# Two-dimensional Fourier mixer with per-head complex MLP, softshrink and residual

A Trainium2 kernel in raw Bass, and a series of changes to it. Each change is traced through the code, then its result is given.

The kernel works through 32 units, one head of 96 channels of one image each, with `tile[s]` holding the input of every second unit. For a unit PE multiplies by DFT tables (`stage_a`, `stage_b`), applies the two complex layers (`stage_c`, `stage_d`), merges the spectrum rows 0 and 64 (`merge_real`) and transforms back (`stage_e`, `stage_f`). Scalar and Vector move results from the eight PSUM banks into `spec`, `xr`, `xi`, `o_r`, `o_i` and `u`, Vector adds the result onto `tile[s]`, and Pool negates two weight slices and duplicates the real rows of `spec`. The Sync queue loads inputs and weights, and the Scalar queue stores the finished tile. Counting semaphores, whose awaited values grow with the unit number except at start-up, order all engines and DMAs.

## The reference

~~~python
import numpy as np
import jax
import jax.numpy as jnp
def _softmax(x, axis=-1):
    return jax.nn.softmax(x, axis=axis)
def _gelu(x):
    return jax.nn.gelu(x, approximate=True)
def _silu(x):
    return jax.nn.silu(x)
def _sigmoid(x):
    return jax.nn.sigmoid(x)
def _layernorm(x, axis=-1, eps=1e-5):
    m = jnp.mean(x, axis=axis, keepdims=True)
    v = jnp.var(x, axis=axis, keepdims=True)
    return (x - m) / jnp.sqrt(v + eps)
def _scatter_add(tgt, idx, src, axis=0):
    return tgt.at[idx].add(src)
def _segment_sum(src, seg, n):
    return jax.ops.segment_sum(src, seg, n)
kernel_name = 'mk_conv_seq_d1_conv_nhwc768_a02469'
def setup_inputs(seed: int = 0):
    np.random.seed(seed)
    _w = jnp.asarray
    def _rec_inputs():
        import jax
        import jax.numpy as jnp
        _gk = jax.random.key(seed)
        x = -4.65e-05 + 0.9999 * jax.random.normal(jax.random.fold_in(_gk, 1), (4, 128, 128, 768), jnp.float32)
        return x
    x = _rec_inputs()
    def _L0_conv_setup():
        import jax, jax.numpy as jnp
        import numpy as np
        NUM_HEADS = 8
        HIDDEN_SIZE = 768
        BLOCK = HIDDEN_SIZE // NUM_HEADS
        FACTOR = 1
        LAMBDA = 0.01
        FRACTION = 1.0
        SCALE = 0.02
        def softshrink(x, lambd):
            return jnp.where(x > lambd, x - lambd, jnp.where(x < -lambd, x + lambd, jnp.zeros_like(x)))
        key = jax.random.key(seed)
        k = jax.random.split(key, 5)
        B, H, W = (4, 128, 128)
        x = jax.random.normal(k[0], (B, H, W, HIDDEN_SIZE), dtype=jnp.float32)
        w1 = SCALE * jax.random.normal(k[1], (2, NUM_HEADS, BLOCK, BLOCK * FACTOR), dtype=jnp.float32)
        b1 = SCALE * jax.random.normal(k[2], (2, NUM_HEADS, BLOCK * FACTOR), dtype=jnp.float32)
        w2 = SCALE * jax.random.normal(k[3], (2, NUM_HEADS, BLOCK * FACTOR, BLOCK), dtype=jnp.float32)
        b2 = SCALE * jax.random.normal(k[4], (2, NUM_HEADS, BLOCK), dtype=jnp.float32)
        return {'x': x, 'w1': w1, 'b1': b1, 'w2': w2, 'b2': b2}
    _L0_conv_all = _L0_conv_setup()
    _L0_conv_in = {k: v for k, v in _L0_conv_all.items() if k in ('w1', 'b1', 'w2', 'b2', )}
    del _L0_conv_all
    return {
        "x": x,
        "L0_conv_w1": _L0_conv_in["w1"],
        "L0_conv_b1": _L0_conv_in["b1"],
        "L0_conv_w2": _L0_conv_in["w2"],
        "L0_conv_b2": _L0_conv_in["b2"],
    }
def reference(x, L0_conv_w1, L0_conv_b1, L0_conv_w2, L0_conv_b2):
    import jax
    import jax.numpy as jnp
    def _L0_conv_ref(x, w1, b1, w2, b2):
        import jax, jax.numpy as jnp
        import numpy as np
        NUM_HEADS = 8
        HIDDEN_SIZE = 768
        BLOCK = HIDDEN_SIZE // NUM_HEADS
        FACTOR = 1
        LAMBDA = 0.01
        FRACTION = 1.0
        SCALE = 0.02
        def softshrink(x, lambd):
            return jnp.where(x > lambd, x - lambd, jnp.where(x < -lambd, x + lambd, jnp.zeros_like(x)))
        bias = x
        dtype = x.dtype
        xf32 = x.astype(jnp.float32)
        B, H, W, C = x.shape
        xs = jnp.fft.rfft2(xf32, axes=(1, 2))
        Wm = W // 2 + 1
        xs = xs.reshape(B, H, Wm, NUM_HEADS, BLOCK)
        total_modes = H // 2 + 1
        kept = int(total_modes * FRACTION)
        lo, hi = (total_modes - kept, min(total_modes + kept, H))
        wk = min(kept, Wm)
        xr = jnp.real(xs[:, lo:hi, :wk])
        xi = jnp.imag(xs[:, lo:hi, :wk])
        o1r = jax.nn.relu(jnp.einsum('bxyhi,hio->bxyho', xr, w1[0]) - jnp.einsum('bxyhi,hio->bxyho', xi, w1[1]) + b1[0])
        o1i = jax.nn.relu(jnp.einsum('bxyhi,hio->bxyho', xi, w1[0]) + jnp.einsum('bxyhi,hio->bxyho', xr, w1[1]) + b1[1])
        o2r = jnp.einsum('bxyho,hoi->bxyhi', o1r, w2[0]) - jnp.einsum('bxyho,hoi->bxyhi', o1i, w2[1]) + b2[0]
        o2i = jnp.einsum('bxyho,hoi->bxyhi', o1i, w2[0]) + jnp.einsum('bxyho,hoi->bxyhi', o1r, w2[1]) + b2[1]
        zr = jnp.zeros((B, H, Wm, NUM_HEADS, BLOCK), dtype=jnp.float32).at[:, lo:hi, :wk].set(o2r)
        zi = jnp.zeros((B, H, Wm, NUM_HEADS, BLOCK), dtype=jnp.float32).at[:, lo:hi, :wk].set(o2i)
        out_c = softshrink(zr, LAMBDA) + 1j * softshrink(zi, LAMBDA)
        out_c = out_c.reshape(B, H, Wm, C)
        out = jnp.fft.irfft2(out_c, s=(H, W), axes=(1, 2))
        return out.astype(dtype) + bias
    def _gn(v, G=32, eps=1e-5):
        B_, H_, W_, C_ = v.shape
        g = v.reshape(B_, H_, W_, G, C_ // G)
        m = jnp.mean(g, axis=(1, 2, 4), keepdims=True)
        s = jnp.var(g, axis=(1, 2, 4), keepdims=True)
        return ((g - m) / jnp.sqrt(s + eps)).reshape(v.shape)
    def _ln_c(v, eps=1e-6):
        m = jnp.mean(v, axis=-1, keepdims=True)
        s = jnp.var(v, axis=-1, keepdims=True)
        return (v - m) / jnp.sqrt(s + eps)
    def _ln_t(v, eps=1e-5):
        m = jnp.mean(v, axis=-1, keepdims=True)
        s = jnp.var(v, axis=-1, keepdims=True)
        return (v - m) / jnp.sqrt(s + eps)
    def _to_tokens(v):
        B_, H_, W_, C_ = v.shape
        return v.reshape(B_, H_ * W_, C_)
    def _from_tokens(t, like):
        return t.reshape(like.shape)
    x = _L0_conv_ref(x, L0_conv_w1, L0_conv_b1, L0_conv_w2, L0_conv_b2)
    return x
_drawn_inputs = setup_inputs
def setup_inputs(seed=0):
    import zlib
    import numpy as np
    out = dict(_drawn_inputs(seed))
    spreads = {}
    factors = {'L0_conv_b1': 200.0, 'L0_conv_b2': 200.0}
    for name, (base, spread) in spreads.items():
        noise = np.random.default_rng([zlib.crc32(name.encode()), seed]).standard_normal(out[name].shape)
        drawn = base * np.exp(spread * noise) if base else spread * noise
        out[name] = jnp.asarray(drawn.astype(out[name].dtype))
    for name, factor in factors.items():
        out[name] = (out[name] * factor).astype(out[name].dtype)
    return out
~~~

## The kernel

This version passes the check below.

~~~python
import concourse.bass as bass
from concourse import mybir
from contextlib import ExitStack
def fourier_mixer_kernel(nc, x, w1, b1, w2, b2, f_w, f_h, g_h, g_w, mirror, turn, out):
    F32 = mybir.dt.float32
    ALU = mybir.AluOpType
    ACT = mybir.ActivationFunctionType
    IMAGES, H, W, CHANNELS = x.shape
    HEADS, C = w1.shape[1], w1.shape[2]
    P = 128
    assert H == W == P
    HALF = P // 2
    LAMBDA = 0.01
    NCOS, NSIN = HALF + 1, HALF - 1
    GC = 4
    GROUPS = C // GC
    A_BANKS = 4
    CK = 4
    CHUNKS = [[0, HALF]] + [list(range(k, min(k + CK, HALF))) for k in range(1, HALF, CK)]
    NCH = len(CHUNKS)
    DK = 2
    MERGED = 1
    BANKS_OF = [[(0, 0, DK)]]
    for ks in CHUNKS[1:]:
        BANKS_OF.append([(1 + sum(map(len, BANKS_OF)) + i, k, min(DK, len(ks) - k))
                         for i, k in enumerate(range(0, len(ks), DK))])
    NB = 1 + sum(map(len, BANKS_OF))
    assert NB % 2 == 0
    LOADS = 4
    HL = H // LOADS
    PAIRS = HEADS // 2
    with ExitStack() as ctx:
        def sb(name, shape, dt=F32):
            return ctx.enter_context(nc.sbuf_tensor(name, shape, dt))
        def sem(name):
            return ctx.enter_context(nc.semaphore(name))
        tile = [sb(f"tile{s}", [P, H, C]) for s in range(2)]
        spec = sb("spec", [P, P + HALF, C])
        real_z = sb("real_z", [P, 2, 2, C])
        xr = [sb(f"xr{i}", [C, CK, P]) for i in range(2)]
        xi = [sb(f"xi{i}", [C, CK, P]) for i in range(2)]
        o_r = [sb(f"o_r{i}", [C + 1, CK, P]) for i in range(2)]
        o_i = [sb(f"o_i{i}", [C, CK, P]) for i in range(2)]
        above = [sb(f"above{i}", [P, 2, DK * C]) for i in range(2)]
        u = [sb(f"u{i}", [P, GC, H]) for i in range(2)]
        w1t = [sb(f"w1t{s}", [C, 3, C]) for s in range(2)]
        w2a = [sb(f"w2a{s}", [C + 1, 2, C]) for s in range(2)]
        w2b = [sb(f"w2b{s}", [C, 2, C]) for s in range(2)]
        b1t = [sb(f"b1t{s}", [C, 2]) for s in range(2)]
        fw = sb("fw", [P, P])
        fh = sb("fh", [P, P])
        gh = sb("gh", [P, P])
        gw = sb("gw", [P, P])
        mir = sb("mir", [P, 3, P])
        sgn = sb("sgn", [P, 2])
        low = sb("low", [P, 1])
        minus = sb("minus", [C, C])
        ones = sb("ones", [P, DK + 1, C])
        bank = [ctx.enter_context(nc.psum_tensor(f"bank{i}", [P, 512], F32)) for i in range(8)]
        b_bank = bank[0:4]
        c_bank = bank[4:6]
        d_bank = bank[6:8]
        consts_in = sem("consts_in")
        set_once = sem("set_once")
        bias_rows_set = sem("bias_rows_set")
        x_loaded = [sem(f"x_loaded{s}") for s in range(2)]
        x_stored = [sem(f"x_stored{s}") for s in range(2)]
        w_loaded = [sem(f"w_loaded{s}") for s in range(2)]
        w_ready = [sem(f"w_ready{s}") for s in range(2)]
        a_done = sem("a_done")
        y_ready = sem("y_ready")
        b_done = sem("b_done")
        b_copied = sem("b_copied")
        x_ready = sem("x_ready")
        c_done = sem("c_done")
        o_ready = sem("o_ready")
        d_done = sem("d_done")
        above_ready = sem("above_ready")
        z_ready = sem("z_ready")
        z_doubled = sem("z_doubled")
        e_done = sem("e_done")
        e_copied = sem("e_copied")
        u_ready = sem("u_ready")
        f_done = sem("f_done")
        added = sem("added")
        x_v = x.rearrange("b h w (g s c) -> b g s w h c", s=2, c=C)
        out_v = out.rearrange("b h w (g s c) -> b g s w h c", s=2, c=C)
        w1_v = w1.rearrange("r (g s) i o -> g s i r o", s=2)
        b1_v = b1.rearrange("r (g s) o -> g s o r", s=2)
        w2_v = w2.rearrange("r (g s) i o -> g s r i o", s=2)
        b2_v = b2.rearrange("r (g s) (a o) -> g s a r o", s=2, a=1)
        W_DMAS = 6
        block = ctx.enter_context(nc.Block())
        @block.sync
        def _(sp):
            for dst, src in ((fw, f_w), (fh, f_h), (gh, g_h), (gw, g_w), (mir, mirror), (sgn, turn)):
                sp.dma_start(dst[:], src).then_inc(consts_in, 16)
            with sp.Fori(0, IMAGES) as b:
                with sp.Fori(0, PAIRS) as g:
                    t = b * PAIRS + g
                    for s in range(2):
                        sp.wait_ge(x_stored[s], t * (16 * LOADS))
                        for q in range(LOADS):
                            sp.dma_start(tile[s][:, q * HL:(q + 1) * HL, :],
                                         x_v[b, g, s, :, q * HL:(q + 1) * HL, :]).then_inc(x_loaded[s], 16)
                        sp.dma_start(w1t[s][:, 0:2, :], w1_v[g, s]).then_inc(w_loaded[s], 16)
                        sp.dma_start(b1t[s][:], b1_v[g, s], allow_slow_non_contiguous=True).then_inc(w_loaded[s], 16)
                        for r in range(2):
                            sp.dma_start(w2a[s][0:C, r, :], w2_v[g, s, r]).then_inc(w_loaded[s], 16)
                        sp.dma_start(w2b[s][:, 1, :], w2_v[g, s, 0]).then_inc(w_loaded[s], 16)
                        sp.dma_start(w2a[s][C:C + 1, :, :], b2_v[g, s]).then_inc(w_loaded[s], 16)
        @block.gpsimd
        def _(pool):
            nc.gpsimd.memset(low[:], -LAMBDA)
            nc.gpsimd.memset(minus[:], -1.0)
            nc.gpsimd.memset(ones[:], 1.0).then_inc(set_once, 1)
            pool.wait_ge(set_once, 1)
            with pool.Fori(0, IMAGES * PAIRS) as t:
                for s in range(2):
                    pool.wait_ge(w_loaded[s], (t + 1) * (16 * W_DMAS))
                    nc.gpsimd.tensor_tensor(w1t[s][:, 2, :], w1t[s][:, 1, :], minus[:], ALU.mult)
                    nc.gpsimd.tensor_tensor(w2b[s][:, 0, :], w2a[s][0:C, 1, :], minus[:],
                                            ALU.mult).then_inc(w_ready[s], 1)
                    for k in range(1, NCH):
                        for j, k0, m in BANKS_OF[k]:
                            ky = CHUNKS[k][k0]
                            if j == MERGED + 1:
                                ky, m = 0, m + 1
                            pool.wait_ge(z_ready, (t * 2 + s) * NB + (j + 1))
                            real = spec[:, ky:ky + m, :]
                            last = nc.gpsimd.tensor_tensor(spec[:, P + ky:P + ky + m, :], real,
                                                           ones[:, 0:m, :], ALU.mult)
                    last.then_inc(z_doubled, 1)
        @block.tensor
        def _(pe):
            def stage_a(n, s):
                for g in range(GROUPS):
                    if g >= A_BANKS:
                        pe.wait_ge(y_ready, n * GROUPS + (g - A_BANKS + 1))
                    for c in range(GC):
                        last = nc.tensor.matmul(b_bank[g % A_BANKS][:, c * P:(c + 1) * P],
                                                tile[s][:, :, g * GC + c], fw[:], start=True, stop=True)
                    last.then_inc(a_done, 1)
            def stage_b(n, s, k):
                if k == 0:
                    pe.wait_ge(y_ready, (n + 1) * GROUPS)
                if k >= 2:
                    pe.wait_ge(x_ready, n * NCH + (k - 1))
                re, im = b_bank[2 * (k % 2)], b_bank[2 * (k % 2) + 1]
                for i, ky in enumerate(CHUNKS[k]):
                    last = nc.tensor.matmul(re[0:C, i * P:(i + 1) * P], spec[:, ky, :], fh[:],
                                            start=True, stop=True)
                    if k:
                        last = nc.tensor.matmul(im[0:C, i * P:(i + 1) * P], spec[:, HALF + ky, :], fh[:],
                                                start=True, stop=True)
                last.then_inc(b_done, 1)
            def stage_c(n, s, k):
                pe.wait_ge(x_ready, n * NCH + (k + 1))
                if k:
                    pe.wait_ge(o_ready, n * NCH + k)
                m = len(CHUNKS[k])
                r, i = xr[k % 2][:, 0:m, :], xi[k % 2][:, 0:m, :]
                W1 = w1t[s]
                for o, (a, b) in zip(c_bank, (((0, r), (2, i)), ((0, i), (1, r)))):
                    nc.tensor.matmul(o[0:C, 0:m * P], W1[:, a[0], :], a[1], start=True, stop=False)
                    last = nc.tensor.matmul(o[0:C, 0:m * P], W1[:, b[0], :], b[1], start=False, stop=True)
                last.then_inc(c_done, 1)
            def stage_d(n, s, k):
                pe.wait_ge(o_ready, n * NCH + (k + 1))
                for j, k0, m in BANKS_OF[k]:
                    if j >= 2:
                        pe.wait_ge(z_ready, n * NB + (j - 1))
                    else:
                        pe.wait_ge(added, n * GROUPS)
                    o = d_bank[j % 2][:, 0:2 * m * C].rearrange("p (r k c) -> p k r c", r=2, c=C)
                    for i in range(m):
                        nc.tensor.matmul(o[:, i], o_r[k % 2][:, k0 + i, :], w2a[s][:], start=True, stop=False)
                        last = nc.tensor.matmul(o[:, i], o_i[k % 2][:, k0 + i, :], w2b[s][:],
                                                start=False, stop=True)
                    last.then_inc(d_done, 1)
            def merge_real(n):
                pe.wait_ge(z_ready, n * NB + 1)
                o = d_bank[MERGED % 2]
                pe.wait_ge(added, n * GROUPS)
                even, odd, minus_odd = mir[:, 0, :], mir[:, 1, :], mir[:, 2, :]
                nc.tensor.matmul(o[:, 0:C], even, real_z[:, 0, 0, :], start=True, stop=False)
                nc.tensor.matmul(o[:, 0:C], minus_odd, real_z[:, 1, 1, :], start=False, stop=True)
                nc.tensor.matmul(o[:, C:2 * C], even, real_z[:, 0, 1, :], start=True, stop=False)
                nc.tensor.matmul(o[:, C:2 * C], odd, real_z[:, 1, 0, :], start=False,
                                 stop=True).then_inc(d_done, 1)
            def stage_e(n, g):
                if g == 0:
                    pe.wait_ge(z_ready, (n + 1) * NB)
                    pe.wait_ge(z_doubled, n + 1)
                if g >= 2:
                    pe.wait_ge(u_ready, n * GROUPS + (g - 1))
                o = c_bank[g % 2][:, :].rearrange("p (c h) -> p c h", c=GC)
                for c in range(GC):
                    nc.tensor.matmul(o[:, c, 0:NCOS], spec[:, 0:P, g * GC + c], gh[:, 0:NCOS],
                                     start=True, stop=True)
                    last = nc.tensor.matmul(o[:, c, NCOS:P], spec[:, HALF:, g * GC + c], gh[:, NCOS:P],
                                            start=True, stop=True)
                last.then_inc(e_done, 1)
            def stage_f(n, g):
                pe.wait_ge(u_ready, n * GROUPS + (g + 1))
                if g >= 2:
                    pe.wait_ge(added, n * GROUPS + (g - 1))
                nc.tensor.matmul(d_bank[g % 2][:, :], gw[:], u[g % 2][:], start=True,
                                 stop=True).then_inc(f_done, 1)
            pe.wait_ge(consts_in, 16 * 6)
            pe.wait_ge(bias_rows_set, 1)
            with pe.Fori(0, IMAGES * PAIRS) as t:
                for s in range(2):
                    n = t * 2 + s
                    pe.wait_ge(x_loaded[s], (t + 1) * (16 * LOADS))
                    stage_a(n, s)
                    pe.wait_ge(w_ready[s], t + 1)
                    for k in range(-2, NCH):
                        if k + 2 < NCH:
                            stage_b(n, s, k + 2)
                        if 0 <= k + 1 < NCH:
                            stage_c(n, s, k + 1)
                        if k == 1:
                            merge_real(n)
                        if k >= 0:
                            stage_d(n, s, k)
                    for g in range(-2, GROUPS):
                        if g >= 0:
                            stage_f(n, g)
                        if g + 2 < GROUPS:
                            stage_e(n, g + 2)
        @block.scalar
        def _(act):
            def copy_y(n, g):
                act.wait_ge(a_done, n * GROUPS + (g + 1))
                nc.scalar.activation(spec[:, 0:P, g * GC:(g + 1) * GC].rearrange("p k c -> p c k"),
                                     b_bank[g % A_BANKS][:, :].rearrange("p (c k) -> p c k", c=GC),
                                     ACT.Copy).then_inc(y_ready, 1)
            def copy_b(n, k):
                act.wait_ge(b_done, n * NCH + (k + 1))
                m = len(CHUNKS[k])
                r, i = xr[k % 2][:, 0:m, :], xi[k % 2][:, 0:m, :]
                re, im = (b_bank[2 * (k % 2) + j][0:C, 0:m * P].rearrange("c (k m) -> c k m", k=m)
                          for j in range(2))
                nc.scalar.activation(r[:, :, 0:NCOS], re[:, :, 0:NCOS], ACT.Copy)
                if k:
                    nc.scalar.activation(i[:, :, 0:NCOS], im[:, :, 0:NCOS], ACT.Copy).then_inc(b_copied, 1)
                else:
                    nc.scalar.activation(r[:, :, NCOS:P], re[:, :, 1:HALF], ACT.Copy)
                    nc.scalar.activation(i[:, :, NCOS:P], re[:, :, NCOS:P], ACT.Copy).then_inc(b_copied, 1)
            def relu(n, s, k):
                act.wait_ge(c_done, n * NCH + (k + 1))
                m = len(CHUNKS[k])
                for j, o in enumerate((o_r, o_i)):
                    last = nc.scalar.activation(o[k % 2][0:C, 0:m, :], c_bank[j][0:C, 0:m * P], ACT.Relu,
                                                bias=b1t[s][:, j:j + 1])
                last.then_inc(o_ready, 1)
            def shrink_above(n, k):
                for j, _, m in BANKS_OF[k]:
                    act.wait_ge(d_done, n * NB + (j + 1))
                    nc.scalar.activation(above[j % 2][:, :, 0:m * C], d_bank[j % 2][:, 0:2 * m * C], ACT.Relu,
                                         bias=low[:]).then_inc(above_ready, 1)
            def copy_e(n, g):
                act.wait_ge(e_done, n * GROUPS + (g + 1))
                if g >= 2:
                    act.wait_ge(f_done, n * GROUPS + (g - 1))
                nc.scalar.activation(u[g % 2][:, :, 0:NCOS],
                                     c_bank[g % 2][:, :].rearrange("p (c h) -> p c h", c=GC)[:, :, 0:NCOS],
                                     ACT.Copy).then_inc(e_copied, 1)
            act.wait_ge(set_once, 1)
            with act.Fori(0, IMAGES) as b:
                with act.Fori(0, PAIRS) as p:
                    t = b * PAIRS + p
                    for s in range(2):
                        n = t * 2 + s
                        for g in range(GROUPS):
                            copy_y(n, g)
                        act.wait_ge(w_loaded[s], (t + 1) * (16 * W_DMAS))
                        for k in range(-2, NCH):
                            if k + 2 < NCH:
                                copy_b(n, k + 2)
                            if 0 <= k + 1 < NCH:
                                relu(n, s, k + 1)
                            if k >= 0:
                                shrink_above(n, k)
                        for g in range(GROUPS):
                            copy_e(n, g)
                        act.wait_ge(added, (n + 1) * GROUPS)
                        for q in range(LOADS):
                            act.dma_start(out_v[b, p, s, :, q * HL:(q + 1) * HL, :],
                                          tile[s][:, q * HL:(q + 1) * HL, :]).then_inc(x_stored[s], 16)
            for s in range(2):
                act.wait_ge(x_stored[s], 16 * LOADS * IMAGES * PAIRS)
        @block.vector
        def _(dve):
            def combine_b(n, k):
                dve.wait_ge(b_copied, n * NCH + (k + 1))
                m = len(CHUNKS[k])
                r, i = xr[k % 2][:, 0:m, :], xi[k % 2][:, 0:m, :]
                re, im = (b_bank[2 * (k % 2) + j][0:C, 0:m * P].rearrange("c (k m) -> c k m", k=m)
                          for j in range(2))
                plus, minus, sin = slice(1, HALF), slice(NCOS, P), slice(NCOS, P)
                if k == 0:
                    nc.vector.memset(i[:, :, 0:NCOS:HALF], 0.0)
                    nc.vector.tensor_scalar(i[:, :, plus], re[:, :, sin], -1.0, None,
                                            ALU.mult).then_inc(x_ready, 1)
                    return
                nc.vector.tensor_tensor(r[:, :, minus], r[:, :, plus], im[:, :, sin], ALU.subtract)
                nc.vector.tensor_tensor(i[:, :, minus], i[:, :, plus], re[:, :, sin], ALU.add)
                nc.vector.tensor_tensor(r[:, :, plus], r[:, :, plus], im[:, :, sin], ALU.add)
                nc.vector.tensor_tensor(i[:, :, plus], i[:, :, plus], re[:, :, sin],
                                        ALU.subtract).then_inc(x_ready, 1)
            def shrink(n, k):
                for i, (j, k0, m) in enumerate(BANKS_OF[k]):
                    dve.wait_ge(above_ready, n * (NB - 1) + (j + 1 if j == 0 else j))
                    if k == 0:
                        dst = real_z[:, :, :, :].rearrange("p r k c -> p r (k c)")
                    else:
                        ky = CHUNKS[k][k0]
                        dst = spec[:, 0:P, :].rearrange("p (r k) c -> p r (k c)", r=2)[:, :, ky * C:(ky + m) * C]
                    nc.vector.scalar_tensor_tensor(
                        dst, d_bank[j % 2][:, 0:2 * m * C].rearrange("p (r c) -> p r c", r=2), LAMBDA,
                        above[j % 2][:, :, 0:m * C], ALU.add, ALU.min).then_inc(z_ready, 1)
            def copy_merged(n):
                dve.wait_ge(d_done, n * NB + (MERGED + 1))
                nc.vector.tensor_copy(spec[:, 0:P:HALF, :],
                                      d_bank[MERGED % 2][:, 0:2 * C].rearrange("p (r c) -> p r c", r=2)
                                      ).then_inc(z_ready, 1)
            def combine_e(n, g):
                dve.wait_ge(e_copied, n * GROUPS + (g + 1))
                o = u[g % 2]
                sin = c_bank[g % 2][:, :].rearrange("p (c h) -> p c h", c=GC)[:, :, NCOS:P]
                nc.vector.scalar_tensor_tensor(o[:, :, P - 1:HALF:-1], sin, sgn[:, 1:2], o[:, :, 1:HALF],
                                               ALU.mult, ALU.add)
                nc.vector.scalar_tensor_tensor(o[:, :, 1:HALF], sin, sgn[:, 0:1], o[:, :, 1:HALF],
                                               ALU.mult, ALU.add).then_inc(u_ready, 1)
            def add_x(n, s, g):
                dve.wait_ge(f_done, n * GROUPS + (g + 1))
                dst = tile[s][:, :, g * GC:(g + 1) * GC].rearrange("p h c -> p c h")
                nc.vector.tensor_tensor(dst, dst, d_bank[g % 2][:, :].rearrange("p (c h) -> p c h", c=GC),
                                        ALU.add).then_inc(added, 1)
            for i in range(2):
                last = nc.vector.memset(o_r[i][C:C + 1, :, :], 1.0)
            last.then_inc(bias_rows_set, 1)
            dve.wait_ge(consts_in, 16 * 6)
            with dve.Fori(0, IMAGES * PAIRS) as t:
                for s in range(2):
                    n = t * 2 + s
                    for k in range(-2, NCH):
                        if k + 2 < NCH:
                            combine_b(n, k + 2)
                        if k == 1:
                            copy_merged(n)
                        if k >= 0:
                            shrink(n, k)
                    for g in range(-2, GROUPS):
                        if g >= 0:
                            add_x(n, s, g)
                        if g + 2 < GROUPS:
                            combine_e(n, g + 2)
_INS = ["x", "L0_conv_w1", "L0_conv_b1", "L0_conv_w2", "L0_conv_b2"]
def _tables(p):
    import numpy as np
    half = p // 2
    angle = 2 * np.pi * (np.outer(np.arange(p), np.arange(half + 1)) % p) / p
    cos, sin = np.cos(angle), np.sin(angle)
    kx = np.concatenate([np.arange(half + 1), -np.arange(1, half)])
    f_w = np.concatenate([cos[:, :half + 1], -sin[:, 1:half]], 1)
    f_h = np.concatenate([cos, sin[:, 1:half]], 1)
    back = 2 * np.pi * (np.outer(kx, np.arange(half + 1)) % p) / p
    g_h = np.concatenate([np.cos(back), np.sin(back)[:, 1:half]], 1)
    g_w = 2 * f_w.T / p ** 2
    g_w[0] /= 2
    g_w[half] /= 2
    partner = np.array([list(kx % p).index((-k) % p) for k in kx])
    same, swap = np.eye(p), np.eye(p)[partner]
    even, odd = (same + swap) / 2, (same - swap) / 2
    mirror = np.stack([even, odd.T, -odd.T], 1)
    turn = np.ones((p, 2))
    turn[:half, 0] = -1
    turn[half:, 1] = -1
    return {k: np.ascontiguousarray(v, np.float32) for k, v in
            dict(f_w=f_w, f_h=f_h, g_h=g_h, g_w=g_w, mirror=mirror, turn=turn).items()}
def kernel(**inputs):
    import numpy as _np
    import concourse.bacc as _bacc
    from concourse import mybir as _mybir
    from concourse.bass_utils import run_bass_kernel_spmd as _run
    nc = _bacc.Bacc("TRN2", target_bir_lowering=False, num_devices=1)
    arrays, args = {}, []
    for name in _INS:
        arrays[f"in_{name}_dram"] = _np.ascontiguousarray(inputs[name])
    for name, a in _tables(128).items():
        arrays[f"const_{name}_dram"] = a
    for name, a in arrays.items():
        args.append(nc.dram_tensor(name, a.shape, _mybir.dt.from_np(a.dtype), kind="ExternalInput").ap())
    shape = inputs["x"].shape
    args.append(nc.dram_tensor("out_0_dram", shape, _mybir.dt.float32, kind="ExternalOutput").ap())
    fourier_mixer_kernel(nc, *args)
    r = _run(nc, [arrays], core_ids=[0])
    return r.results[0]["out_0_dram"]
~~~

## The check

Each version is built for the chip and then run in the instruction-level simulator with its race detector on. The run must end, and the outputs must be finite and agree with the reference within bounds. A version can fail by a data race (a PSUM bank conflict among them), a semaphore race, a deadlock, NaN or inf, wrong values, a read of memory that it has not written, or a refusal by the build. The simulator fills memory that was never written with NaN and refuses most reads of bytes that still belong to an earlier tile.

## Change 1, to the kernel above

~~~diff
--- before.py
+++ after.py
@@ -55,6 +55,7 @@
         sgn = sb("sgn", [P, 2])
         low = sb("low", [P, 1])
         minus = sb("minus", [C, C])
+        started = sb("started", [P, 1])
         ones = sb("ones", [P, DK + 1, C])
         bank = [ctx.enter_context(nc.psum_tensor(f"bank{i}", [P, 512], F32)) for i in range(8)]
         b_bank = bank[0:4]
@@ -62,7 +63,6 @@
         d_bank = bank[6:8]
         consts_in = sem("consts_in")
         set_once = sem("set_once")
-        bias_rows_set = sem("bias_rows_set")
         x_loaded = [sem(f"x_loaded{s}") for s in range(2)]
         x_stored = [sem(f"x_stored{s}") for s in range(2)]
         w_loaded = [sem(f"w_loaded{s}") for s in range(2)]
@@ -99,7 +99,7 @@
                 with sp.Fori(0, PAIRS) as g:
                     t = b * PAIRS + g
                     for s in range(2):
-                        sp.wait_ge(x_stored[s], t * (16 * LOADS))
+                        sp.wait_ge(x_stored[s], t * (16 * LOADS) + 1)
                         for q in range(LOADS):
                             sp.dma_start(tile[s][:, q * HL:(q + 1) * HL, :],
                                          x_v[b, g, s, :, q * HL:(q + 1) * HL, :]).then_inc(x_loaded[s], 16)
@@ -171,7 +171,7 @@
                     if j >= 2:
                         pe.wait_ge(z_ready, n * NB + (j - 1))
                     else:
-                        pe.wait_ge(added, n * GROUPS)
+                        pe.wait_ge(added, n * GROUPS + 1)
                     o = d_bank[j % 2][:, 0:2 * m * C].rearrange("p (r k c) -> p k r c", r=2, c=C)
                     for i in range(m):
                         nc.tensor.matmul(o[:, i], o_r[k % 2][:, k0 + i, :], w2a[s][:], start=True, stop=False)
@@ -181,7 +181,7 @@
             def merge_real(n):
                 pe.wait_ge(z_ready, n * NB + 1)
                 o = d_bank[MERGED % 2]
-                pe.wait_ge(added, n * GROUPS)
+                pe.wait_ge(added, n * GROUPS + 1)
                 even, odd, minus_odd = mir[:, 0, :], mir[:, 1, :], mir[:, 2, :]
                 nc.tensor.matmul(o[:, 0:C], even, real_z[:, 0, 0, :], start=True, stop=False)
                 nc.tensor.matmul(o[:, 0:C], minus_odd, real_z[:, 1, 1, :], start=False, stop=True)
@@ -204,11 +204,11 @@
             def stage_f(n, g):
                 pe.wait_ge(u_ready, n * GROUPS + (g + 1))
                 if g >= 2:
-                    pe.wait_ge(added, n * GROUPS + (g - 1))
+                    pe.wait_ge(added, n * GROUPS + g)
                 nc.tensor.matmul(d_bank[g % 2][:, :], gw[:], u[g % 2][:], start=True,
                                  stop=True).then_inc(f_done, 1)
             pe.wait_ge(consts_in, 16 * 6)
-            pe.wait_ge(bias_rows_set, 1)
+            pe.wait_ge(added, 1)
             with pe.Fori(0, IMAGES * PAIRS) as t:
                 for s in range(2):
                     n = t * 2 + s
@@ -285,12 +285,12 @@
                                 shrink_above(n, k)
                         for g in range(GROUPS):
                             copy_e(n, g)
-                        act.wait_ge(added, (n + 1) * GROUPS)
+                        act.wait_ge(added, (n + 1) * GROUPS + 1)
                         for q in range(LOADS):
                             act.dma_start(out_v[b, p, s, :, q * HL:(q + 1) * HL, :],
                                           tile[s][:, q * HL:(q + 1) * HL, :]).then_inc(x_stored[s], 16)
             for s in range(2):
-                act.wait_ge(x_stored[s], 16 * LOADS * IMAGES * PAIRS)
+                act.wait_ge(x_stored[s], 16 * LOADS * IMAGES * PAIRS + 1)
         @block.vector
         def _(dve):
             def combine_b(n, k):
@@ -340,8 +340,8 @@
                 nc.vector.tensor_tensor(dst, dst, d_bank[g % 2][:, :].rearrange("p (c h) -> p c h", c=GC),
                                         ALU.add).then_inc(added, 1)
             for i in range(2):
-                last = nc.vector.memset(o_r[i][C:C + 1, :, :], 1.0)
-            last.then_inc(bias_rows_set, 1)
+                nc.vector.memset(o_r[i][C:C + 1, :, :], 1.0).then_inc(x_stored[i], 1)
+            nc.vector.memset(started[:], 0.0).then_inc(added, 1)
             dve.wait_ge(consts_in, 16 * 6)
             with dve.Fori(0, IMAGES * PAIRS) as t:
                 for s in range(2):
~~~

The change removes `bias_rows_set`, lets the start-up memsets add one to each `x_stored[s]` and to `added`, and raises the waits on those semaphores by one. Two things are to be checked: whether every wait on `added` and `x_stored` counts the extra increment, and whether `pe.wait_ge(added, 1)` orders both bias rows of `o_r` before the matmuls that read them.

The memset of `started` adds one to `added`, and every `add_x` adds one more, 24 per unit. The Scalar queue waits for `(n + 1) * GROUPS + 1`, which is every increment through unit n. `stage_d` and `merge_real` wait for `n * GROUPS + 1`, all of the earlier units. `stage_f` waits for `n * GROUPS + g`: one start-up increment, the earlier units and g - 1 calls of this one, the last of them on its own bank. Each `x_stored[s]` holds 1 from a memset and gains 4 * 16 = 64 per trip, so `t * (16 * LOADS) + 1` and the final 1025 ask for everything. Every wait counts the extra one.

The memsets of `o_r[i][C:C + 1, :, :]` start at partition 96 and that of `started` at partition 0. The Trainium skill, page "VectorE: DVE Perf Modes", says that an output starting in another quadrant than the last one holds the instruction until every earlier Vector instruction has finished. The first increment of `added` thus follows both bias rows, and `pe.wait_ge(added, 1)` stands before the loop whose `stage_d` reads them.

Verdict: it passes the check.

Result: the version passed the check.

## Change 2, to the kernel above

~~~diff
--- before.py
+++ after.py
@@ -127,9 +127,7 @@
                             if j == MERGED + 1:
                                 ky, m = 0, m + 1
                             pool.wait_ge(z_ready, (t * 2 + s) * NB + (j + 1))
-                            real = spec[:, ky:ky + m, :]
-                            last = nc.gpsimd.tensor_tensor(spec[:, P + ky:P + ky + m, :], real,
-                                                           ones[:, 0:m, :], ALU.mult)
+                            last = nc.gpsimd.tensor_copy(spec[:, P + ky:P + ky + m, :], spec[:, ky:ky + m, :])
                     last.then_inc(z_doubled, 1)
         @block.tensor
         def _(pe):
~~~

The change replaces Pool's multiplication of rows of `spec` by `ones` with a `tensor_copy` between the same rows. Two things are to be checked: whether each `z_ready` wait covers every row the copy reads, the rows of `copy_merged` included, and whether `z_doubled` rises only after all rows that `stage_e` reads from the upper part of `spec` are written.

`z_ready` rises 34 times per unit (`NB` = 34): `shrink` for `j` = 0, then `copy_merged`, then `shrink` for `j` = 2 to 33. For `j` = 2 Pool sets `ky, m = 0, m + 1`, copies rows 0 to 2 and waits for three increments of the unit. They include `copy_merged`, which writes rows 0 and 64, and the `shrink` of rows 1 and 2. `j` = 3 waits for four and copies rows 3 and 4; `j` = 33 waits for all 34 and copies row 63. Every row is final when it is read, and sources 0 to 63 do not overlap destinations 128 to 191.

The 32 copies fill rows 128 to 191, and the last one carries `.then_inc(z_doubled, 1)`. The Trainium skill, page "GPSIMD Engine Reference", says that a core serves the same 16 partitions of every instruction, starts the next after its share, and that completion needs all eight cores. The increment therefore follows all 32 copies. `stage_e` at `g == 0` waits for `z_doubled` at n + 1 before it reads `spec[:, HALF:, g * GC + c]`.

Verdict: it passes the check.

Result: the version passed the check.

## Change 3, on top of change 1

~~~diff
--- before.py
+++ after.py
@@ -285,7 +285,7 @@
                                 shrink_above(n, k)
                         for g in range(GROUPS):
                             copy_e(n, g)
-                        act.wait_ge(added, (n + 1) * GROUPS + 1)
+                        act.wait_ge(added, (n + 1) * GROUPS)
                         for q in range(LOADS):
                             act.dma_start(out_v[b, p, s, :, q * HL:(q + 1) * HL, :],
                                           tile[s][:, q * HL:(q + 1) * HL, :]).then_inc(x_stored[s], 16)
~~~

The change lowers by one the value of `added` that the Scalar queue awaits before it stores `tile[s]`. Two things are to be checked: whether `added` reaches `(n + 1) * GROUPS` only after `add_x` has written the last channel group of `tile[s]`, and whether the stores from `tile[s]` finish before `sp` loads that buffer again.

The memset of `started` puts `added` at 1, and each `add_x` adds one. In unit 0 `added` is 24 once `add_x` for `g` = 22 has finished and 25 after `g` = 23. The Scalar queue now waits for `(n + 1) * GROUPS`, which is 24. That value stands while the last call has still to write `tile[s][:, :, 92:96]`.

The four stores behind the wait read all 96 channels of `tile[s]`. The last `add_x` waits for `f_done`, and the chain behind it reaches `x_stored[0]` through the Sync wait of trip 0, whose value 1 counts the memset and no store. So the write and the stores' reads are unordered in both directions. This is a data race on `tile[0]`, and on a chip `out` can receive channels 92 to 95 without their mixed term.

For the reload, `sp` waits for `t * (16 * LOADS) + 1`: the memset's 1 and 64 for each earlier trip. That needs every store in full, so this place holds. The race at the first place decides.

Verdict: it fails with a data race.

Result: the version failed with a data race.

~~~text
RaceCondition: Single-core race (core 0)
WRITE(tile0) without proper synchronization with prior op READ(tile0) that updates x_stored0 to 17, but this WRITE only waited on x_stored0 >= 1. The prior op is SDMA packets on HWDGE queue of Activation (qActDynamicHW) engines 0,1,2,3,4,5,6,7,8,9,10,11,12,13,14,15 (#0 on engine 0).
Prior Instruction I-2924 : ACT DMACopy out=[dt.float32@out_0_dram_set:R[Activation_tmp_2922][[768, 128], [98304, 32], [1, 96]], R64[Activation_bcreg1_lo:Activation_bcreg1_hi]] in=[dt.float32@tile0_set:[[12288, 128], [96, 32], [1, 96]], R64[Activation_bcreg1_lo:Activation_bcreg1_hi]] queue=qActDynamicHW mode=Copy oob_is_err=True cce_op=AluOpType.bypass single_packet=False ant_dge_precooked=True  update:S[x_stored0]+=16
[cut]
~~~

## Change 4, on top of change 1

~~~diff
--- before.py
+++ after.py
@@ -171,7 +171,7 @@
                     if j >= 2:
                         pe.wait_ge(z_ready, n * NB + (j - 1))
                     else:
-                        pe.wait_ge(added, n * GROUPS + 1)
+                        pe.wait_ge(added, n * GROUPS)
                     o = d_bank[j % 2][:, 0:2 * m * C].rearrange("p (r k c) -> p k r c", r=2, c=C)
                     for i in range(m):
                         nc.tensor.matmul(o[:, i], o_r[k % 2][:, k0 + i, :], w2a[s][:], start=True, stop=False)
@@ -181,7 +181,7 @@
             def merge_real(n):
                 pe.wait_ge(z_ready, n * NB + 1)
                 o = d_bank[MERGED % 2]
-                pe.wait_ge(added, n * GROUPS + 1)
+                pe.wait_ge(added, n * GROUPS)
                 even, odd, minus_odd = mir[:, 0, :], mir[:, 1, :], mir[:, 2, :]
                 nc.tensor.matmul(o[:, 0:C], even, real_z[:, 0, 0, :], start=True, stop=False)
                 nc.tensor.matmul(o[:, 0:C], minus_odd, real_z[:, 1, 1, :], start=False, stop=True)
~~~

The change lowers by one the value of `added` awaited in `stage_d` for `j` below 2 and in `merge_real`. Two things are to be checked: whether the previous unit's last `add_x` read of `d_bank[0]` has finished before `stage_d` writes that bank, and whether its last `add_x` read of `d_bank[1]` has finished before `merge_real` writes that one.

`added` holds 1 from the memset of `started` and gains 24 per unit. In unit n - 1 the even groups of `add_x` read `d_bank[0]`, the last of them `g` = 22, whose increment brings the count to 1 + (n - 1) * 24 + 23 = n * 24. `stage_d` for `j` = 0 writes that bank behind a wait for exactly `n * GROUPS`. The last read of `d_bank[0]` has finished.

`merge_real` writes `d_bank[1]`, whose last reader is `g` = 23 with increment n * 24 + 1, one more than its own wait asks. The Scalar queue ends unit n - 1 with `act.wait_ge(added, (n + 1) * GROUPS + 1)`, there n * 24 + 1, and issues `copy_y` of unit n only behind it. `stage_b` with `k == 0` waits for `y_ready` at (n + 1) * 24, so all those copies are done and that wait has passed. PE reaches `stage_b` at `k` = -2 and `merge_real` at `k` = 1, and matmuls start in program order. The read of `d_bank[1]` is over. Unit 0 has no earlier reader.

Verdict: it passes the check.

Result: the version passed the check.

## Change 5, on top of change 1

~~~diff
--- before.py
+++ after.py
@@ -99,7 +99,7 @@
                 with sp.Fori(0, PAIRS) as g:
                     t = b * PAIRS + g
                     for s in range(2):
-                        sp.wait_ge(x_stored[s], t * (16 * LOADS) + 1)
+                        sp.wait_ge(x_stored[s], t * (16 * LOADS))
                         for q in range(LOADS):
                             sp.dma_start(tile[s][:, q * HL:(q + 1) * HL, :],
                                          x_v[b, g, s, :, q * HL:(q + 1) * HL, :]).then_inc(x_loaded[s], 16)
~~~

The change lowers by one the value of `x_stored[s]` that `sp` awaits before it loads `tile[s]`. Two things are to be checked: whether the first loads, at `t` equal to 0, need no ordering behind the start-up memsets, and whether `x_stored[s]` can reach `t * (16 * LOADS)` only after every earlier store from `tile[s]` has finished reading it.

At `t` equal to 0 the wait asks for 0 and never blocks. The loads behind it write `tile[s]`, `w1t[s]`, `b1t[s]`, `w2a[s]` and `w2b[s]`; Vector's start-up memsets write row 96 of `o_r[i]` and `started`. These are separate tensors, and PE's reads of the bias rows stand behind `pe.wait_ge(added, 1)`. The first loads need no order behind the memsets.

During trip 0 `x_stored[s]` receives 1 from a memset and 16 from each of four stores, 65 in all. At `t` = 1 `sp` waits for 64. The Trainium skill, page "DMA: Bandwidth & Descriptors", says that a 128-partition DMA runs on 16 engines, that each posts its own +1 when its share has landed, and that only the full count means all data landed.

The memset's 1 and 63 engine increments already make 64. The wait can pass while one engine still works on its share of a store, and the load then overwrites `tile[s]` under that read. This is a semaphore race that also harms a chip: part of `out` can carry the next pair's input.

Verdict: it fails with a semaphore race.

Result: the version failed with a semaphore race.

~~~text
SemaphoreRace: SP (I-4303) waits for semaphore $104 x_stored0 >= 64, which can be met part-way through DVE (I-3413) (incremented it to 1), Activation (I-2924) (incremented it to 17), Activation (I-2929) (incremented it to 33), Activation (I-2934) (incremented it to 49), Activation (I-2939) (incremented it to 65): on hardware the wait may pass before all of it has landed.
~~~

## Change 6, to the kernel above

~~~diff
--- before.py
+++ after.py
@@ -118,8 +118,8 @@
             with pool.Fori(0, IMAGES * PAIRS) as t:
                 for s in range(2):
                     pool.wait_ge(w_loaded[s], (t + 1) * (16 * W_DMAS))
-                    nc.gpsimd.tensor_tensor(w1t[s][:, 2, :], w1t[s][:, 1, :], minus[:], ALU.mult)
-                    nc.gpsimd.tensor_tensor(w2b[s][:, 0, :], w2a[s][0:C, 1, :], minus[:],
+                    nc.gpsimd.tensor_scalar(w1t[s][:, 2, :], w1t[s][:, 1, :], -1.0, None, ALU.mult)
+                    nc.gpsimd.tensor_scalar(w2b[s][:, 0, :], w2a[s][0:C, 1, :], -1.0, None,
                                             ALU.mult).then_inc(w_ready[s], 1)
                     for k in range(1, NCH):
                         for j, k0, m in BANKS_OF[k]:
~~~

The change negates the two weight slices on Pool with `tensor_scalar` and the immediate -1.0 where `tensor_tensor` multiplied by `minus`. Two things are to be checked: whether `tensor_scalar` on `nc.gpsimd` accepts these operands and negates the same blocks of `w1t[s]` and `w2b[s]`, and whether `w_ready[s]` rises only after both slices that the matmuls read are written.

Both new lines pass an output, one input, `-1.0`, `None` and `ALU.mult`, the form that `combine_b` uses on `nc.vector`. The operands are fp32 slices of the SBUF tensors `w1t[s]`, `w2a[s]` and `w2b[s]`, which Pool can reach. Pool runs one-input elementwise instructions as well as two-input ones, and fp32 multiplication is what it already runs in this kernel. The slices are the same: `w1t[s][:, 1, :]` into `w1t[s][:, 2, :]`, and `w2a[s][0:C, 1, :]` into `w2b[s][:, 0, :]`, 96 by 96 each. `minus` was filled with -1.0, so every product is the same.

The second line alone carries `.then_inc(w_ready[s], 1)`. Both lines cover partitions 0 to 95; each Pool core finishes its 16 partitions of the first before it starts the second, and completion needs every core. The increment therefore follows both slices. Their inputs stand behind `w_loaded[s]` at `(t + 1) * (16 * W_DMAS)`, all six weight DMAs. PE waits for `w_ready[s]` at t + 1 before the chunk loop, in which `stage_c` reads `w1t[s]` and `stage_d` reads `w2b[s]`.

Verdict: it passes the check.

Result: the version passed the check.
